# A change to a kernel

A Trainium2 kernel in raw Bass. Each change is traced through the code before it is run; then its result is given, and at the end why.

## The inputs

From the reference program:

~~~python
kernel_name = 'mk_conv_seq_d1_conv_nhwc128_r4_9134ee'
~~~

The reference program's inputs, by name, type and shape:

~~~text
x: float32 [8, 16, 128, 32]
L0_conv_g1: float32 [32]
L0_conv_b1: float32 [32]
L0_conv_qkv_w: float32 [32, 96]
L0_conv_qkv_b: float32 [96]
L0_conv_rpb: float32 [441, 4]
L0_conv_proj_w: float32 [32, 32]
L0_conv_proj_b: float32 [32]
L0_conv_g2: float32 [32]
L0_conv_b2: float32 [32]
L0_conv_fc1_w: float32 [32, 128]
L0_conv_fc1_b: float32 [128]
L0_conv_fc2_w: float32 [128, 32]
L0_conv_fc2_b: float32 [32]
~~~

## The kernel

This version passes the check below. Parts that the changes do not touch are left out, as marked.

~~~python
from contextlib import ExitStack
import concourse.bass as bass
from concourse import mybir
B, H, W, C = 8, 16, 128, 32
HEADS, HD = 4, 8
WH, WW, SHIFT = 4, 32, 2
TOK = WH * WW
GW = W // WW
NG = H // WH
WPI = GW * NG
F = 4 * C
IMG = WPI * C
SCALE = HD ** -0.5
EPS = 1e-5
SLOT_PARTS = ((0, 0, 0, 1, 2, 1), (2, 1, 0, 0, 0, 1))
HIGH, MID, LOW = 0, 1, 2
AUX = 6
NBUF = 3
ROW = GW * 2 * NG * TOK
PAIRS = B * WPI // 2
# ... lines 21 to 38 stand in the diff
        def sb(name, shape, dt=fp32):
            return ctx.enter_context(nc.sbuf_tensor(name, shape, dt))
        def sem(name):
            return ctx.enter_context(nc.semaphore(name))
        def two(name):
            return [sem(name + "0"), sem(name + "1")]
        X = sb("X", [128, B * IMG])
        par = sb("par", [128, NPCOL])
        def P(name):
            lo, hi = PCOL[name]
            return par[:, lo:hi]
# ... lines 50 to 56 left out
        wv = sb("wv_s", [128, 128])
        w1 = sb("w1_s", [128, F])
# ... lines 59 to 61 left out
        pb = sb("pb_full", [128, C])
# ... lines 63 to 79 left out
        yT = sb("yT", [128, 2, 512])
        yT2 = sb("yT2", [128, B, 512])
        va = sb("va", [128, 2, 16 + WPI * HEADS * 32])
# ... lines 83 to 89 stand in the diff
        m_tok = sb("m_tok", [128, 512])
        xT = sb("xT", [128, 512])
        res = sb("res", [128, 2, IMG])
        hT = [t[:, 2, :].bitcast(fp32) for t in (q_rows, k_rows)]
        def psum(name, cols):
            return ctx.enter_context(nc.psum_tensor(name, [128, cols], fp32))
# ... lines 96 to 102 stand in the diff
            return ps2 if j in (1, 3) else ps1
        def mlp_home(m, lo):
            return (pav, pch)[m % 2] if m < B - 1 else (Q1 if lo else Q0)
        d_x = [sem(f"d_x{b}") for b in range(B)]
        d_par, d_reli, d_relj = two("d_par"), sem("d_reli"), sem("d_relj")
        d_relraw, d_relscr = sem("d_relraw"), sem("d_relscr")
        d_aux = [sem(f"d_aux{i}") for i in range(NBUF)]
        d_scr = [sem("d_scr_hi"), sem("d_scr_mid"), sem("d_scr_lo")]
        d_first, d_aux_first = sem("d_first"), sem("d_aux_first")
        sel_zero, sel_ready, sel_done = sem("sel_zero"), sem("sel_ready"), sem("sel_done")
        q_first, k_first, k_last, lo_first = sem("q_first"), sem("k_first"), sem("k_last"), sem("lo_first")
        d_qk = [sem(f"d_qk{i}") for i in range(NBUF)]
        d_m = two("d_m")
        d_out = two("d_out")
        zero_q = [sem(f"zero_q{i}") for i in range(NBUF)]
        zero_k = [sem(f"zero_k{i}") for i in range(NBUF)]
        zero_ready, va_ready, half_ready = sem("zero_ready"), sem("va_ready"), sem("half_ready")
        w_ready, b_ps, b_ready, pb_ps, pb_ready = (sem("w_ready"), sem("b_ps"), sem("b_ready"), sem("pb_ps"),
                                                   sem("pb_ready"))
        ident_ready, reli_ready = sem("ident_ready"), sem("reli_ready")
        relj_hi, relj_rest, relj_mid, relj_low = sem("relj_hi"), sem("relj_rest"), sem("relj_mid"), sem("relj_low")
        sum_done, mean_done, xc_done, sq_done = two("sum_done"), two("mean_done"), two("xc_done"), two("sq_done")
        vsum_done, var_done, rstd_done, yn_done = two("vsum_done"), two("var_done"), two("rstd_done"), two("yn_done")
        yTp_done = two("yTp_done")
        yT_done, yT2_done, xpb_done, xmb_done = sem("yT_done"), sem("yT2_done"), sem("xpb_done"), sem("xmb_done")
        qk_done, hi_done, rest_done = sem("qk_done"), sem("hi_done"), sem("rest_done")
        mid_done, lo_done, vp_done, va_done = sem("mid_done"), sem("lo_done"), sem("vp_done"), sem("va_done")
        s1_done, max_done, mT_done = sem("s1_done"), sem("max_done"), sem("mT_done")
# ... lines 131 to 136 stand in the diff
        mtok_done, res_done, xT_done = sem("mtok_done"), sem("res_done"), sem("xT_done")
        rel_raw, rel_rest = prob[:, 2, 0:512], prob[:, 3, 0:512]
        block = ctx.enter_context(nc.Block())
        def after(eng, s, count):
            if count > 0:
                eng.wait_ge(s, count)
        def first_norm(n):
            return (1, 0) if n == 1 else (0, max(n - 1, 0))
        def second_norm(m):
            return 1, m + 1
        def img(b):
            return X[:, b * IMG:(b + 1) * IMG]
        def per_window(t):
            return t.rearrange("p (n c) -> p n c", c=C)
# ... lines 151 to 154 left out
        def gather_first(eng, part, qk):
            eng.wait_ge(d_scr[part], 16)
            eng.wait_ge((zero_q, zero_k)[qk][0], 1)
            for s in range(6):
                if SLOT_PARTS[qk][s] == part:
                    dst = (q_rows, k_rows)[qk][s:128:8, 0, :].rearrange("p (a n) -> p a n", n=512)
                    src = scratch[0, part].rearrange("u a k e n -> k e (u a) n")[qk]
                    eng.dma_start(dst[:, 4:8], src[:, 4:8]).then_inc(d_first, 16)
        def window_rows(P_, hh, wi):
            at = ((P_ % PPI // 2 * 2 + hh) * NG + 2 * (P_ % 2) + wi) * TOK
# ... lines 165 to 167 left out
        def gather(eng, n, part, qk):
            eng.wait_ge(d_scr[part], 16 * (n + 1))
            if n >= NBUF:
                eng.wait_ge(s2_done, PPI * (n - NBUF + 1))
            else:
                eng.wait_ge((zero_q, zero_k)[qk][n], 1)
            for s in range(6):
                if SLOT_PARTS[qk][s] == part:
                    dst = (q_rows, k_rows)[qk][s:128:8, n % NBUF, :].rearrange("p (a n) -> p a n", n=512)
                    src = scratch[n % 2, part].rearrange("u a k e n -> k e (u a) n")[qk]
                    eng.dma_start(dst, src).then_inc(d_qk[n % NBUF], 16)
# ... lines 179 to 185 left out
        def first_scores(p, place):
            if place == "end":
                return () if p in (5, 6) else range(p + LEAD + (p > 6), min(p + LEAD + 1 + (p > 6), PAIRS))
            return {(5, "scores"): (9,), (6, "bias"): (10,), (7, "values"): (11,)}.get((p, place), ())
        def first_maxima(p):
            return [j for place in ("values", "bias", "scores", "end") for j in first_scores(p, place)]
# ... lines 192 to 197 stand in the diff
            return p in (2, 4)
        @block.sync
        def _(sp):
            sp.dma_start(img(0), x[:, 0:IMG]).then_inc(d_x[0], 16)
            sp.dma_start(img(1), x[:, IMG:2 * IMG]).then_inc(d_x[1], 16)
            sp.dma_start(par[:, PSPLIT:], params[:, PSPLIT:]).then_inc(d_par[1], 16)
            sp.dma_start(prob[:, 2, 0:512], rel_j_in).then_inc(d_relraw, 16)
            sp.dma_start(img(2), x[:, 2 * IMG:3 * IMG]).then_inc(d_x[2], 16)
            sp.dma_start(prob[:, 0, 0:512], rel_i_in).then_inc(d_reli, 16)
            sp.dma_start(aux_first[:].bitcast(fp32),
                         aux_in.rearrange("k j n -> (k j) n")[:, 0:ROW // 4].rearrange("r (a n) -> a r n", n=256)) \
                .then_inc(d_aux_first, 16)
            def aux_rows(i):
                lo = 0 if i else ROW // 2
                sp.wait_ge(zero_q[i], 1)
                sp.dma_start(q_rows[AUX:128:8, i, lo:].bitcast(fp32), aux_in[0, :, lo // 2:]).then_inc(d_aux[i], 16)
                sp.wait_ge(zero_k[i], 1)
                sp.dma_start(k_rows[AUX:128:8, i, lo:].bitcast(fp32), aux_in[1, :, lo // 2:]).then_inc(d_aux[i], 16)
# ... lines 216 to 218 left out
            for part in range(3):
                sp.wait_ge((relj_hi, relj_mid, relj_low)[part], 1)
                sp.dma_start(rel_scratch[part].rearrange("j c n -> c j n"), rel_parts[:, part, :]).then_inc(d_relscr, 16)
            def scatter(n, part):
# ... lines 223 to 226 left out
                sp.wait_ge((hi_done, mid_done, lo_done)[part], low_parts(n, 1) if part == LOW else 2 * n + 2)
                sp.dma_start(scratch[n % 2, part].rearrange("u a k e n -> (a k e) u n"),
                             parts[:, n % 2, part, :, :]).then_inc(d_scr[part], 16)
            def clear_max(n):
                sp.wait_ge(s2_done, PPI * (n - NBUF + 1))
                dst = q_rows[AUX:128:32, n % NBUF, :].bitcast(fp32)
                sp.dma_start(dst, aux_in[0, 0:1, :].to_broadcast([4, ROW // 2])).then_inc(d_qk[n % NBUF], 16)
            def send_max(k):
                b, wx = k // GW, k % GW
# ... lines 236 to 241 stand in the diff
                             parts[:, 0, part, 1, :]).then_inc(d_scr[part], 16)
            scatter_first(HIGH)
            sp.wait_ge(d_relscr, 48)
            sp.dma_start(rel_j[0:96].rearrange("p c e h n -> p (c e h n)"),
                         rel_scratch.rearrange("a j c n -> (a j) (c n)")).then_inc(d_relj, 16)
# ... lines 247 to 252 left out
            for p in range(FIRST, PAIRS):
                b, s = p // PPI, p % PPI
# ... lines 255 to 261 left out
                if p == 0:
                    scatter(1, LOW)
                    gather(sp, 1, HIGH, 1)
# ... lines 265 to 270 stand in the diff
                    sp.dma_start(img(b + 4), x[:, (b + 4) * IMG:(b + 5) * IMG]).then_inc(d_x[b + 4], 16)
                if 2 <= n < B:
                    if s == 3:
# ... lines 274 to 298 left out
        def _(pool):
# ... lines 300 to 311 left out
            for qk in range(2):
                lo = PCOL["id3"][0] + 16 * qk
                for part in range(4):
                    at = [i for i in range(7) if (SLOT_PARTS[qk] + (3,))[i] == part]
# ... lines 316 to 319 left out
            def mean_of(t):
                i, seq = t
                pool.wait_ge(sum_done[i], seq + 1)
                after(pool, xc_done[i], seq)
                pool.tensor_scalar(mean[:, i, :], ssum[:, i, :], 1.0 / C, None, ALU.mult).then_inc(mean_done[i], 1)
            def variance_of(t):
                i, seq = t
                pool.wait_ge(vsum_done[i], seq + 1)
                after(pool, rstd_done[i], seq)
                pool.tensor_scalar(var[:, i, :], vsum[:, i, :], 1.0 / C, EPS, ALU.mult, ALU.add).then_inc(var_done[i], 1)
            def center(t, n):
                i, seq = t
                pool.wait_ge(mean_done[i], seq + 1)
                after(pool, yn_done[i], seq)
                pool.tensor_tensor(per_window(xc[:, i, :]), per_window(img(n)),
                                   mean[:, i, :].unsqueeze(2).to_broadcast([128, WPI, C]),
                                   ALU.subtract).then_inc(xc_done[i], 1)
            def power(t):
                i, seq = t
                pool.wait_ge(var_done[i], seq + 1)
                after(pool, yn_done[i], seq)
                pool.tensor_tensor(rstd[:, i, :], var[:, i, :], neghalf[:], ALU.pow).then_inc(rstd_done[i], 1)
            def scale(t):
                i, seq = t
                pool.wait_ge(rstd_done[i], seq + 1)
                pool.wait_ge(xc_done[i], seq + 1)
                if i == 1 and seq:
                    after(pool, yT2_done, seq - 1)
                else:
                    after(pool, yTp_done[i], seq)
                pool.tensor_tensor(per_window(yn[:, i, :]), per_window(xc[:, i, :]),
                                   rstd[:, i, :].unsqueeze(2).to_broadcast([128, WPI, C]),
                                   ALU.mult).then_inc(yn_done[i], 1)
# ... lines 353 to 358 left out
            def square(t):
                i, seq = t
                pool.wait_ge(xc_done[i], seq + 1)
                pool.wait_ge(vsum_done[i], seq)
                pool.tensor_tensor(sq[:, i, :], xc[:, i, :], xc[:, i, :], ALU.mult).then_inc(sq_done[i], 1)
# ... lines 364 to 367 left out
            def add_proj_bias(b):
                pool.wait_ge(pb_ready, 1)
                pool.wait_ge(xc_done[first_norm(b)[0]], first_norm(b)[1] + 1)
                pool.tensor_tensor(per_window(img(b)), per_window(img(b)),
                                   pb[:].unsqueeze(1).to_broadcast([128, WPI, C]), ALU.add).then_inc(xpb_done, 1)
            def add_mlp_bias(m):
                pool.wait_ge(xc_done[1], m + 2)
                pool.tensor_tensor(per_window(img(m)), per_window(img(m)),
                                   P("fc2b").unsqueeze(1).to_broadcast([128, WPI, C]), ALU.add).then_inc(xmb_done, 1)
            power(first_norm(0))
            power(first_norm(1))
            pool.wait_ge(yn_done[1], 1)
            center(first_norm(2), 2)
# ... lines 381 to 383 left out
            power(first_norm(2))
            scale(first_norm(2))
# ... lines 386 to 389 left out
            values_home(1)
            for p in range(0, PAIRS + 1):
                b, s = p // PPI, p % PPI
# ... lines 393 to 402 stand in the diff
                if s == 2 and n < B:
# ... lines 404 to 422 stand in the diff
            power(second_norm(B - 1))
            scale(second_norm(B - 1))
            add_mlp_bias(B - 1)
        @block.vector
        def _(dve):
            dve.memset(zero[:], 0.0).then_inc(zero_ready, 1)
            dve.memset(k_rows[:, 0, ROW // 2:].bitcast(fp32), 0.0).then_inc(zero_k[0], 1)
            def sums(t, n):
                i, seq = t
                after(dve, xc_done[i], seq)
                dve.tensor_reduce(ssum[:, i, :], per_window(img(n)), AX.X, ALU.add).then_inc(sum_done[i], 1)
            def means(t, n):
                i, seq = t
                sums(t, n)
                dve.wait_ge(sum_done[i], seq + 1)
                dve.tensor_scalar(mean[:, i, :], ssum[:, i, :], 1.0 / C, None, ALU.mult).then_inc(mean_done[i], 1)
            def square_sums(t):
                i, seq = t
                dve.wait_ge(sq_done[i], seq + 1)
                after(dve, rstd_done[i], seq)
                dve.tensor_reduce(vsum[:, i, :], per_window(sq[:, i, :]), AX.X, ALU.add).then_inc(vsum_done[i], 1)
            def variances(t):
# ... lines 445 to 447 left out
                dve.tensor_scalar(var[:, i, :], vsum[:, i, :], 1.0 / C, EPS, ALU.mult, ALU.add).then_inc(var_done[i], 1)
            def center(t, n):
                i, seq = t
                dve.wait_ge(mean_done[i], seq + 1)
                after(dve, yn_done[i], seq)
                dve.tensor_tensor(per_window(xc[:, i, :]), per_window(img(n)),
                                  mean[:, i, :].unsqueeze(2).to_broadcast([128, WPI, C]),
                                  ALU.subtract).then_inc(xc_done[i], 1)
            def scale(t):
                i, seq = t
                if i == 1 and seq:
                    after(dve, yT2_done, seq - 1)
                dve.wait_ge(rstd_done[i], seq + 1)
                dve.tensor_tensor(per_window(yn[:, i, :]), per_window(xc[:, i, :]),
                                  rstd[:, i, :].unsqueeze(2).to_broadcast([128, WPI, C]),
                                  ALU.mult).then_inc(yn_done[i], 1)
            def remainder(n, i, src):
# ... lines 465 to 470 left out
                dve.scalar_tensor_tensor(rest[:, u, :], src, qk_bias[:], parts[:, n % 2, HIGH, u, :],
                                         ALU.add, ALU.subtract).then_inc(rest_done, 1)
            def row_max(j):
                k = j // 2
                dve.wait_ge(s1_done, j + 1)
                if j % 2 == 0:
                    after(dve, mT_done, k - 1)
# ... lines 478 to 498 stand in the diff
                after(dve, res_done, m)
                dve.transpose(m_tok[:, lo:hi], mlp_home(m, lo)[:, lo:hi]).then_inc(mtok_done, 1)
            def add_residual(m, lo=0, hi=512):
                dve.wait_ge(mtok_done, m + 1 + lo // 256)
                dve.wait_ge(xmb_done, m + 1)
                after(dve, d_out[m % 2], 16 * (m // 2))
                dve.tensor_tensor(res[:, m % 2, lo:hi], m_tok[:, lo:hi], img(m)[:, lo:hi], ALU.add).then_inc(res_done, 1)
            def channels_second(m):
                i, seq = second_norm(m)
                dve.wait_ge(yn_done[i], seq + 1)
                dve.transpose(yT2[:, m, :], yn[:, i, :]).then_inc(yT2_done, 1)
            def square(t):
                i, seq = t
                dve.wait_ge(xc_done[i], seq + 1)
                after(dve, vsum_done[i], seq)
                dve.tensor_tensor(sq[:, i, :], xc[:, i, :], xc[:, i, :], ALU.mult).then_inc(sq_done[i], 1)
# ... lines 515 to 518 left out
            dve.tensor_tensor(wqk_c[:], P("wqk"), P("colscale"), ALU.mult).then_inc(w_ready, 1)
            dve.wait_ge(w_ready, 1)
            dve.tensor_scalar(wqk[:], wqk_c[:], P("g1"), None, ALU.mult).then_inc(w_ready, 1)
# ... lines 522 to 533 left out
            dve.tensor_copy(b1wide[:], P("b1").to_broadcast([128, 128])).then_inc(w_ready, 1)
            dve.tensor_scalar(wv[:], P("wv"), P("g1"), None, ALU.mult).then_inc(w_ready, 1)
            dve.tensor_scalar(w1[:], P("w1"), P("g2"), None, ALU.mult).then_inc(w_ready, 1)
# ... lines 537 to 545 left out
            dve.tensor_scalar(v_bias[:], Q0[:, 0:128], P("vb"), None, ALU.add).then_inc(b_ready, 1)
# ... lines 547 to 550 left out
            dve.tensor_tensor(f_bias[:], Q0[:, 128:129], P("fc1b"), ALU.add).then_inc(b_ready, 1)
            dve.wait_ge(pb_ps, 1)
            dve.tensor_tensor(pb[:], Q0[:, 256:256 + C], P("pb"), ALU.add).then_inc(pb_ready, 1)
# ... lines 554 to 556 left out
            dve.tensor_copy(k_rows[:, 0, 1024:1536], pch[:]).then_inc(k_first, 1)
# ... lines 558 to 560 left out
            row_max(2)
            row_max(3)
            remainder(1, 0, pav[:])
# ... lines 564 to 596 stand in the diff
                    row_max(j)
                if s == 4 and b == B - 1:
                    dve.wait_ge(x2_done, 2 * b)
                    means(second_norm(b - 1), b - 1)
                    center(second_norm(b - 1), b - 1)
                    square(second_norm(b - 1))
                    variances(second_norm(b - 1))
            add_attention(OCTETS - 2)
            channels_second(B - 2)
            copy_oT(OCTETS - 1)
            normalize(OCTETS - 1)
            copy_onT(OCTETS - 1)
            mlp_tokens(0)
            add_attention(OCTETS - 1)
            dve.wait_ge(x2_done, OCTETS)
# ... lines 612 to 631 left out
        def _(act):
            def square(t):
                i, seq = t
                act.wait_ge(xc_done[i], seq + 1)
                after(act, vsum_done[i], seq)
                act.activation(sq[:, i, :], xc[:, i, :], ACT.Square).then_inc(sq_done[i], 1)
            def copy_yT(n, src):
# ... lines 639 to 641 left out
                act.activation(yT[:, n % 2, :], src, ACT.Copy).then_inc(yT_done, 1)
# ... lines 643 to 647 left out
            def middle_part(n, i):
                act.wait_ge(rest_done, 2 * n + i + 1)
                after(act, d_scr[MID], 16 * (n - 1))
                act.activation(parts[:, n % 2, MID, slot(n, i), :], rest[:, slot(n, i), :], ACT.Copy).then_inc(mid_done, 1)
            def values(n):
# ... lines 653 to 655 left out
                src = pq[:].rearrange("p (u x) -> p u x", u=2)[:, :, 0:256].rearrange("p u (i c) -> p u i c", c=HD)
                act.activation(dst, src, ACT.Copy).then_inc(va_done, 1)
            def max_rows(k):
                act.wait_ge(mT_done, k + 1)
                after(act, d_m[k % 2], 16 * (k // 2))
                act.activation(m_rows[:, k % 2, :], Q1[0:32, 0:TOK], ACT.Copy).then_inc(mrow_done, 1)
# ... lines 662 to 670 left out
            act.dma_start(par[:, 0:PSPLIT], params[:, 0:PSPLIT]).then_inc(d_par[0], 16)
            act.wait_ge(zero_ready, 1)
            act.activation(k_rows[:, 1, :].bitcast(fp32), zero[:].to_broadcast([128, ROW // 2]),
                           ACT.Copy).then_inc(zero_k[1], 1)
            act.activation(q_rows[:, 1, :].bitcast(fp32), zero[:].to_broadcast([128, ROW // 2]),
                           ACT.Copy).then_inc(zero_q[1], 1)
            square(first_norm(0))
            act.wait_ge(d_par[0], 16)
            act.activation(ident_b[:], P("ident"), ACT.Copy).then_inc(ident_ready, 1)
            square(first_norm(1))
            act.wait_ge(d_par[1], 16)
            act.activation(id3_b[:], P("id3"), ACT.Copy).then_inc(ident_ready, 1)
            act.wait_ge(d_relraw, 16)
            act.activation(rel_parts[:, HIGH, :], rel_raw, ACT.Copy).then_inc(relj_hi, 1)
            copy_yT(0, Q0)
            act.wait_ge(relj_rest, 1)
            act.activation(rel_parts[:, MID, :], rel_rest, ACT.Copy).then_inc(relj_mid, 1)
            act.wait_ge(d_reli, 16)
            act.activation(rel_i[:].rearrange("p e h n -> p (e h n)"), prob[:, 0, 0:512],
                           ACT.Copy).then_inc(reli_ready, 1)
# ... lines 691 to 697 left out
            act.activation(q_rows[:, 0, 0:1024], ps1[:], ACT.Copy).then_inc(q_first, 1)
            act.wait_ge(sel_done, 2)
            act.activation(k_rows[:, 0, 1536:2048], pav[:], ACT.Copy).then_inc(k_last, 1)
            act.activation(q_rows[:, 0, 1024:2048], pq[:], ACT.Copy).then_inc(q_first, 1)
            square(first_norm(2))
            gather_first(act, MID, 0)
            gather_first(act, MID, 1)
            for p in range(FIRST, PAIRS):
                b, s = p // PPI, p % PPI
                n = b + 2
                if p >= 0 and n < B:
                    if s == 0:
                        copy_yT(n, Q1 if b else Q0)
                    if s == 1:
# ... lines 712 to 721 stand in the diff
                        act.wait_ge(va_ready, 4)
                    values(b + 1)
# ... lines 724 to 737 stand in the diff
                    middle_part(n, s // 2)
                if p == -1:
                    act.wait_ge(va_ready, 2)
                    values(0)
                    high_part(1, 0, pav[:])
                    high_part(1, 1, pch[:])
                    middle_part(1, 0)
# ... lines 745 to 752 stand in the diff
                    gelu(m, 1)
            act.wait_ge(fc1_done, 2 * B)
            for lo in (0, 256):
                dst = hT[(B - 1) % 2][:, 1024:2048].rearrange("p (w n) -> p w n", n=512)[:, :, lo:lo + 256]
                src = FC1[(2 * B - 1) % 3][:].rearrange("p (w n) -> p w n", n=512)[:, :, lo:lo + 256]
                act.activation(dst, src, ACT.Gelu, bias=f_bias[:]).then_inc(gelu_done, 1)
        @block.tensor
        def _(pe):
            def transpose_first(n, dst):
                i, seq = first_norm(n)
                pe.wait_ge(yn_done[i], seq + 1)
                for g in range(NG):
                    mm = pe.transpose(dst[:, 128 * g:128 * (g + 1)], yn[:, i, 128 * g:128 * (g + 1)], P("ident"))
# ... lines 766 to 779 stand in the diff
                        at = 128 * g + 64 * c
                        for u in range(2):
                            rows = slice(64 * u, 64 * (u + 1))
                            mm = pe.matmul((Q1, Q0)[u][64 * c:64 * (c + 1), 64 * g:64 * (g + 1)],
                                           yT[rows, n % 2, at:at + 64], wv[rows, rows], start=True, stop=True)
                mm.then_inc(vp_done, 1)
            def transpose_max(k):
                pe.wait_ge(mmid_done, k + 1)
                if k:
                    pe.wait_ge(mrow_done, k)
                    pe.wait_ge(va_done, min((2 * k + 1) // PPI + 1, B))
# ... lines 791 to 812 left out
            def scores_s1(j):
# ... lines 814 to 824 left out
                for hh in range(2):
                    for wi in range(2):
                        rows = window_rows(j, hh, wi)
                        at = 256 * hh + 128 * wi
                        for c in range(2):
                            half = slice(rows.start + 64 * c, rows.start + 64 * (c + 1))
                            for e in range(2):
                                mm = pe.matmul(home[64 * c:64 * (c + 1), 512 * e + at:512 * e + at + TOK],
# ... lines 833 to 835 left out
                mm.then_inc(s1_done, 1)
# ... lines 837 to 847 left out
            def scores_s2(j):
# ... lines 849 to 851 left out
                for hh in range(2):
                    for wi in range(2):
                        rows = window_rows(j, hh, wi)
                        at = 256 * hh + 128 * wi
                        for c in range(2):
                            half = slice(rows.start + 64 * c, rows.start + 64 * (c + 1))
                            for e in range(2):
                                mm = pe.matmul(ps2[64 * c:64 * (c + 1), 512 * e + at:512 * e + at + TOK],
# ... lines 860 to 863 left out
            def weighted_values(j):
# ... lines 865 to 872 left out
                for wi in range(2):
                    g, wx = 2 * (j % 2) + wi, j % PPI // 2
                    for h in range(HEADS):
                        at = 16 * (1 - wi) + (((wx // 2 * NG + g) * 2 + wx % 2) * HEADS + h) * 32
                        src = (h % 2) * 512 + (h // 2) * 256 + wi * 128
                        mm = pe.matmul(pav[32 * h:32 * (h + 1), 128 * (j % 4):128 * (j % 4 + 1)],
# ... lines 879 to 881 left out
            def fc1(m):
# ... lines 883 to 892 left out
                for wx in range(GW):
                    bank = FC1[(2 * m + wx // 2) % 3][:, 512 * (wx % 2):512 * (wx % 2 + 1)]
                    mm = pe.matmul(bank, w1[32 * wx:32 * (wx + 1), :], yT2[32 * wx:32 * (wx + 1), m, :], start=True,
# ... lines 896 to 898 left out
            def fc2_last():
# ... lines 900 to 902 left out
                for half in range(2):
                    lo, hi = 256 * half, 256 * (half + 1)
                    pe.wait_ge(gelu_done, 2 * B + half)
                    for wx in range(GW):
                        mm = pe.matmul(mlp_home(B - 1, lo)[32 * wx:32 * (wx + 1), lo:hi], P("w2"),
                                       hT[(B - 1) % 2][:, 512 * wx + lo:512 * wx + hi], start=False, stop=True)
                    mm.then_inc(fc2_done, 1)
            def fc2(m):
                pe.wait_ge(gelu_done, 2 * m + (2 if m < B - 1 else 0))
                if m == 0:
                    pe.wait_ge(oT_done, OCTETS)
                elif m == 1:
                    pe.wait_ge(x2_done, OCTETS)
# ... lines 916 to 920 left out
                for lo, hi in parts_of:
                    for wx in range(GW):
                        mm = pe.matmul(mlp_home(m, lo)[32 * wx:32 * (wx + 1), lo:hi], P("w2"),
                                       hT[m % 2][:, 512 * wx + lo:512 * wx + hi], start=True, stop=True)
                    mm.then_inc(fc2_done, 1)
            pe.wait_ge(w_ready, 1)
            mm = pe.matmul(ps1[:, 0:1], wqk_c[0:64, :], P("b1")[0:64, :], start=True, stop=True)
            mm.then_inc(b_ps, 1)
# ... lines 929 to 931 left out
            def select_rows(blocks, homes, spare=0):
                for part in (3, HIGH, MID, LOW):
# ... lines 934 to 936 left out
                    if part < 3:
                        pe.wait_ge((hi_done, mid_done, lo_first)[part], 1)
                    for qk in range(2):
                        for i, a in enumerate(blocks):
                            rows = slice(32 * a, 32 * a + 32)
                            src = aux_first[rows, :] if part == 3 else parts[rows, 0, part, 0, :]
                            mm = pe.matmul(homes[qk][i], sel[rows, qk, part, :], src, start=part == 3, stop=part == LOW)
                mm.then_inc(sel_done, 1)
# ... lines 945 to 952 left out
            pe.matmul(Q0[:, 0:128], P("wv"), b1wide[:], start=True, stop=True)
            pe.matmul(Q0[:, 128:129], P("w1")[0:32, :], P("b2")[0:32, :], start=True, stop=True).then_inc(b_ps, 1)
# ... lines 955 to 959 left out
            pe.matmul(Q0[:, 256:256 + C], v_bias[:], P("wpb"), start=True, stop=True).then_inc(pb_ps, 1)
# ... lines 961 to 965 left out
            select_rows((2, 3), ((Q1, Q0), (pch[:], pav[:])))
            pe.wait_ge(reli_ready, 1)
# ... lines 968 to 1002 stand in the diff
                n = b + 2
                def first_ahead(place):
# ... lines 1005 to 1013 stand in the diff
                        pe.wait_ge(va_done, n - 1)
                        pe.wait_ge(mrow_done, p // 2 + 1)
                        transpose_first(n, Q1)
# ... lines 1017 to 1023 stand in the diff
                        pe.wait_ge(rest_done, 2 * n + 2)
                    project_v(b + 1)
                if p > 6 and p % 2 == 0 and (p + 2) // 2 < GROUPS and not rows_behind_bias(p):
# ... lines 1027 to 1031 left out
                if p == -3:
                    pe.wait_ge(q_first, 2)
                    keep_busy(3, Q0[:, 0:128])
                if p == -1:
                    project_v(0)
                if 0 <= p - AV_LAG < PAIRS:
# ... lines 1038 to 1081 left out
def _pack(p):
# ... lines 1083 to 1087 left out
    def part(name):
        lo, hi = PCOL[name]
        return a[:, lo:hi]
# ... lines 1091 to 1093 left out
    scale = np.tile(np.repeat([SCALE, 1.0], 16), 4).astype(np.float32)
    put("qks", scale[:, None])
    put("colscale", scale[None, :])
    put("vb", np.tile(p["qkv_b"][2 * C:], GW)[:, None])
# ... lines 1098 to 1100 left out
    put("w1", np.tile(p["fc1_w"], (GW, 1)))
    put("w2", p["fc2_w"])
    put("id3", np.tile(np.eye(32, dtype=np.float32), (4, 1)))
    wqk, wv, wp, qkb = part("wqk"), part("wv"), part("wp"), part("qkb")
    part("wpb")[0:C] = p["proj_w"]
    for hh in range(2):
        heads = [2 * hh + e for e in range(2)]
        for qk in range(2):
            cols = np.concatenate([C * qk + HD * h + np.arange(HD) for h in heads])
            for wx in range(GW):
                at = 64 * (wx % 2) + 32 * hh + 16 * qk
                wqk[C * wx:C * (wx + 1), at:at + 16] = p["qkv_w"][:, cols]
                qkb[at:at + 16, 0] = p["qkv_b"][cols]
    for wx in range(GW):
        wv[C * wx:C * (wx + 1), C * wx:C * (wx + 1)] = p["qkv_w"][:, 2 * C:]
    for gp in range(2):
        for h in range(HEADS):
# ... lines 1118 to 1123 stand in the diff
    t = rpb.T.reshape(2, 2, 2 * WH - 1, 2 * WW - 1)
    y, xx = np.divmod(np.arange(TOK), WW)
    dy, dx = y[:, None] - y[None, :] + WH - 1, xx[:, None] - xx[None, :] + WW - 1
# ... lines 1127 to 1130 left out
def _aux():
    import numpy as np
    y, xx = np.divmod(np.arange(TOK), WW)
    below, right = y >= WH - SHIFT, xx >= WW - SHIFT
    q = np.zeros((16, GW, 2, NG, TOK), np.float32)
    k = np.zeros((16, GW, 2, NG, TOK), np.float32)
# ... lines 1137 to 1148 left out
    return np.ascontiguousarray(packed.astype(np.uint32)).view(np.float32)
def kernel(**inputs):
# ... lines 1151 to 1155 left out
    arrays = {"x_tok": _to_tokens(p["x"]), "params": _pack(p), "bias_i": rel_i, "bias_j": rel_j, "aux_rows": _aux()}
    nc = bacc.Bacc("TRN2", target_bir_lowering=False, num_devices=1)
    ins = [nc.dram_tensor(k, v.shape, mybir.dt.float32, kind="ExternalInput").ap() for k, v in arrays.items()]
# ... lines 1159 to 1164 stand in the diff
~~~

## The check

Each version is built for the chip and then run in the instruction-level simulator with its race detector on. The run must end, and the outputs must be finite and agree with the reference within bounds. A version can fail by a data race, a semaphore race, a deadlock, NaN or inf, wrong values, a read of memory that it has not written, or a refusal by the build. The simulator fills memory that was never written with NaN and refuses most reads of bytes that still belong to an earlier tile.

## Change 1, to the kernel above

~~~diff
--- before.py
+++ after.py
@@ -21,18 +21,19 @@
 PPI = WPI // 2
 GROUPS = PAIRS // 2
 OCTETS = PAIRS // 4
+BY_ROWS = 11
 LEAD = 4
 AV_LAG = 2
 NPROB = 4
 _WIDTHS = dict(g1=1, b1=1, qkb=1, qks=1, colscale=128, wqk=128, ident=128, id3=32,
-               g2=1, b2=1, fc1b=1, fc2b=C, vb=1, wv=128, wp=128, wpb=C, pb=C, w1=F, w2=C)
+               g2=1, b2=1, fc1b=1, fc2b=C, vb=1, wv=128, wp=128, wpr=64, wpb=C, pb=C, w1=F, w2=C)
 PCOL, _at = {}, 0
 for _n, _w in _WIDTHS.items():
     PCOL[_n] = (_at, _at + _w)
     _at += _w
 NPCOL = _at
 PSPLIT = PCOL["g2"][0]
-def swin_kernel(nc, x, params, rel_i_in, rel_j_in, aux_in, scratch, rel_scratch, out):
+def swin_kernel(nc, x, params, rel_i_in, rel_j_in, aux_in, scratch, rel_scratch, sum_scratch, out):
     fp32, bf16 = mybir.dt.float32, mybir.dt.bfloat16
     ALU, ACT, AX = mybir.AluOpType, mybir.ActivationFunctionType, mybir.AxisListType
     with ExitStack() as ctx:
@@ -83,7 +84,11 @@
         m_parts = sb("m_parts", [128, 2, 32])
         m_rows = sb("m_rows", [32, 2, TOK], bf16)
         prob = sb("prob", [128, NPROB, 1024])
-        oT = sb("oT", [128, 512])
+        oT = sb("oT", [128, 2, 512])
+        sums_col = sb("sums_col", [128, 2, 32])
+        rec_col = sb("rec_col", [128, 2, 32])
+        rec_wide = sb("rec_wide", [128, 2, 512])
+        scaled = sb("scaled", [128, 512])
         rec = sb("rec", [128, 32])
         onorm = sb("onorm", [128, 256])
         onT = sb("onT", [128, 256])
@@ -96,7 +101,6 @@
         ps1, ps2, pqc = psum("ps1", 1024), psum("ps2", 1024), psum("pq", 1536)
         pav = psum("pav", 512)
         pq, pch = pqc[:, 0:1024], pqc[:, 1024:1536]
-        po = pqc[:, 512:1536].rearrange("p (g x) -> p g x", g=NG)[:, :, 0:2 * C]
         Q1, Q0 = pq[:, 0:512], pq[:, 512:1024]
         FC1 = (ps1, pq, ps2)
         def first_home(j):
@@ -131,6 +135,8 @@
         mmid_done, mrow_done = sem("mmid_done"), sem("mrow_done")
         s2_done, exp_done, av_done = sem("s2_done"), sem("exp_done"), sem("av_done")
         oT_done, otok_done, rec_done, on_done = sem("oT_done"), sem("otok_done"), sem("rec_done"), sem("on_done")
+        d_sums, d_recs, d_wide = two("d_sums"), two("d_recs"), two("d_wide")
+        rcol_done, scaled_done = sem("rcol_done"), sem("scaled_done")
         onTp_done, onT_done, proj_done, x2_done = (sem("onTp_done"), sem("onT_done"), sem("proj_done"),
                                                    sem("x2_done"))
         fc1_done, gelu_done, fc2_done = sem("fc1_done"), sem("gelu_done"), sem("fc2_done")
@@ -192,6 +198,13 @@
         def middles(p):
             odd = [j for j in first_maxima(p - 1) if j % 2 == 1] if p - 1 >= 0 else []
             return [j // 2 for j in odd]
+        def second_begin(m):
+            return PPI * (m + 2) if 2 * m + 1 < BY_ROWS else PPI * (m + 1) + 4
+        def second_due(p, steps):
+            return [m for m in range(B - 2) if p - second_begin(m) == steps]
+        def octet_at(p, steps, rows):
+            q, r = divmod(p - steps, 4)
+            return r == 0 and (0 <= q < BY_ROWS if rows else BY_ROWS <= q < OCTETS)
         def rows_behind_bias(p):
             return p in (-2, 0, 6) or p > 0 and p % PPI == 0 and p // PPI + 2 < B
         def late_rows(p):
@@ -236,6 +249,15 @@
                 sp.wait_ge(mrow_done, k + 1)
                 sp.dma_start(q_rows[AUX:128:32, b % NBUF, wx * 1024:(wx + 1) * 1024],
                              m_rows[:, k % 2, :]).then_inc(d_m[k % 2], 16)
+            def write_recs(q):
+                sp.wait_ge(rcol_done, q + 1)
+                after(sp, d_wide[q % 2], 16 * (q // 2))
+                sp.dma_start(sum_scratch[q % 2], rec_col[:, q % 2, :]).then_inc(d_recs[q % 2], 16)
+            def spread_recs(q):
+                sp.wait_ge(d_recs[q % 2], 16 * (q // 2 + 1))
+                after(sp, scaled_done, q - 1)
+                sp.dma_start(rec_wide[:, q % 2, :],
+                             sum_scratch[q % 2].unsqueeze(1).to_broadcast([8, 16, 512])).then_inc(d_wide[q % 2], 16)
             def scatter_first(part):
                 sp.wait_ge((hi_done, mid_done, lo_done)[part], low_parts(0, 1) if part == LOW else 2)
                 sp.dma_start(scratch[0, part, 1].rearrange("a k e n -> (a k e) n"),
@@ -265,6 +287,10 @@
                     gather(sp, 1, MID, 0)
                     gather(sp, 1, LOW, 0)
                     gather(sp, 1, LOW, 1)
+                if octet_at(p, 7, True):
+                    write_recs((p - 7) // 4)
+                if octet_at(p, 8, True):
+                    spread_recs((p - 8) // 4)
                 if p == 3:
                     aux_rows(2)
                 if s == (1 if b else 3) and b + 4 < B:
@@ -393,10 +419,6 @@
                 n = b + 2
                 for k in middles(p):
                     middle_max(k)
-                if s == 0 and 0 <= b - 2 < B - 2:
-                    scale(second_norm(b - 2))
-                if s == 1 and 0 <= b - 2 < B - 2:
-                    add_mlp_bias(b - 2)
                 if s == 1 and b + 3 < B:
                     mean_of(first_norm(b + 3))
                     center(first_norm(b + 3), b + 3)
@@ -404,19 +426,24 @@
                     low_part(n, 0)
                 if s == 2 and b < B:
                     add_proj_bias(b)
-                if s == 4 and 0 <= b - 1 < B - 2:
-                    mean_of(second_norm(b - 1))
-                    center(second_norm(b - 1), b - 1)
+                for m in second_due(p, 3):
+                    variance_of(second_norm(m))
+                    power(second_norm(m))
                 if s == 4 and n < B:
                     low_part(n, 1)
+                for m in second_due(p, 4):
+                    scale(second_norm(m))
+                for m in second_due(p, 0):
+                    mean_of(second_norm(m))
+                    center(second_norm(m), m)
                 if s == 5 and b + 3 < B:
                     variance_of(first_norm(b + 3))
                     power(first_norm(b + 3))
                     scale(first_norm(b + 3))
-                if s == 7 and 0 <= b - 1 < B:
-                    if b - 1 < B - 2:
-                        variance_of(second_norm(b - 1))
-                    power(second_norm(b - 1))
+                for m in second_due(p, 7 if p < PAIRS - PPI else 5):
+                    add_mlp_bias(m)
+                if p == PAIRS - 1:
+                    power(second_norm(B - 2))
                 if p == PAIRS:
                     add_mlp_bias(B - 2)
             square(second_norm(B - 1))
@@ -478,21 +505,28 @@
                 dst = full_max(k).rearrange("p e (a g) -> p e a g", g=NG)[:, :, :, 2 * (j % 2):2 * (j % 2) + 2]
                 dve.tensor_reduce(dst, first_home(j)[:].rearrange("p (a u n) -> p a u n", u=2, n=TOK), AX.X, ALU.max,
                                   negate=True).then_inc(max_done, 1)
+            def invert_sums(q):
+                dve.wait_ge(d_sums[q % 2], 16 * (q // 2 + 1))
+                after(dve, d_recs[q % 2], 16 * (q // 2))
+                dve.reciprocal(rec_col[:, q % 2, :], sums_col[:, q % 2, :]).then_inc(rcol_done, 1)
+            def scale_values(q):
+                dve.wait_ge(d_wide[q % 2], 16 * (q // 2 + 1))
+                after(dve, proj_done, q)
+                dve.tensor_tensor(scaled[:], oT[:, q % 2, :], rec_wide[:, q % 2, :], ALU.mult).then_inc(scaled_done, 1)
             def normalize(q):
-                dve.wait_ge(otok_done, q + 1)
+                r = q - BY_ROWS
+                dve.wait_ge(otok_done, r + 1)
                 o = pch[:].rearrange("p (n c) -> p n c", c=16)
-                after(dve, on_done, q)
+                after(dve, on_done, r)
                 dve.reciprocal(rec[:].unsqueeze(2), o[:, :, HD:HD + 1]).then_inc(rec_done, 1)
-                dve.wait_ge(rec_done, q + 1)
+                dve.wait_ge(rec_done, r + 1)
                 dve.tensor_tensor(onorm[:].rearrange("p (n d) -> p n d", d=HD), o[:, :, 0:HD],
                                   rec[:].unsqueeze(2).to_broadcast([128, 32, HD]), ALU.mult).then_inc(on_done, 1)
             def add_attention(q):
                 dve.wait_ge(proj_done, q + 1)
                 dve.wait_ge(xpb_done, q // 2 + 1)
                 xs = img(q // 2).rearrange("p (g t c) -> p t g c", g=NG, t=GW)[:, 2 * (q % 2):2 * (q % 2) + 2]
-                src = po.rearrange("p g (t c) -> p t g c", c=C)
-                if q >= OCTETS - 2:
-                    src = pch[:, 0:256].rearrange("p (t g c) -> p t g c", t=2, g=NG)
+                src = (Q0 if q < BY_ROWS else pch)[:, 0:256].rearrange("p (t g c) -> p t g c", t=2, g=NG)
                 dve.tensor_tensor(xs, xs, src, ALU.add).then_inc(x2_done, 1)
             def mlp_tokens(m, lo=0, hi=512):
                 dve.wait_ge(fc2_done, m + 1 + lo // 256)
@@ -564,33 +598,39 @@
             remainder(1, 1, pch[:])
             def copy_oT(q):
                 dve.wait_ge(av_done, 4 * q + 4)
-                dve.wait_ge(otok_done, q)
-                dve.tensor_copy(oT[:], pav[:]).then_inc(oT_done, 1)
+                dve.wait_ge(otok_done, q - 1 - BY_ROWS)
+                dve.tensor_copy(oT[:, q % 2, :], pav[:]).then_inc(oT_done, 1)
             def copy_onT(q):
-                dve.wait_ge(onTp_done, q + 1)
+                dve.wait_ge(onTp_done, q - BY_ROWS + 1)
                 dve.wait_ge(proj_done, q)
                 dve.tensor_copy(onT[:], pch[:, 0:256]).then_inc(onT_done, 1)
             for p in range(PAIRS):
                 b, s = p // PPI, p % PPI
                 n = b + 2
-                if p % 4 == 0 and 0 <= (p - 8) // 4 < OCTETS:
+                if octet_at(p, 12, True):
+                    add_attention((p - 12) // 4)
+                if octet_at(p, 8, False):
                     add_attention((p - 8) // 4)
+                if octet_at(p, 7, True):
+                    invert_sums((p - 7) // 4)
+                if octet_at(p, 11, True):
+                    scale_values((p - 11) // 4)
                 if s == 0 and 3 <= b + 3 < B:
                     dve.wait_ge(d_x[b + 3], 16)
                     sums(first_norm(b + 3), b + 3)
-                if p % 4 == 2 and 0 <= (p - 6) // 4 < OCTETS:
+                if octet_at(p, 6, False):
                     normalize((p - 6) // 4)
                 if p >= 0 and n < B and s in (1, 3):
                     remainder(n, s // 2, (Q1, Q0)[s // 2])
-                if s == 6 and 0 <= b - 2 < B - 2:
-                    channels_second(b - 2)
-                if s == 4 and 0 <= b - 1 < B - 2:
-                    dve.wait_ge(x2_done, 2 * b)
-                    sums(second_norm(b - 1), b - 1)
+                for m in second_due(p, 7):
+                    channels_second(m)
+                for m in second_due(p, 0):
+                    dve.wait_ge(x2_done, 2 * m + 2)
+                    sums(second_norm(m), m)
                 if s == 5 and 3 <= b + 3 < B:
                     square_sums(first_norm(b + 3))
-                if s == 7 and 0 <= b - 1 < B - 2:
-                    square_sums(second_norm(b - 1))
+                for m in second_due(p, 3):
+                    square_sums(second_norm(m))
                 if s == 7 and b == B - 1:
                     scale(second_norm(b - 1))
                 for j in first_maxima(p):
@@ -712,10 +752,10 @@
                         high_part(n, 0, Q1)
                     if s == 2:
                         high_part(n, 1, Q0)
-                if p % 4 == 3 and 0 <= (p - 7) // 4 < OCTETS:
+                if octet_at(p, 7, False):
                     q = (p - 7) // 4
-                    act.wait_ge(onTp_done, q + 1)
-                    after(act, proj_done, q)
+                    act.wait_ge(onTp_done, q - BY_ROWS + 1)
+                    act.wait_ge(proj_done, q)
                     act.activation(onT[:], pch[:, 0:256], ACT.Copy).then_inc(onT_done, 1)
                 if s == 5 and 1 <= b + 1 < B:
                     if b == 0:
@@ -724,14 +764,22 @@
                 if p % 4 == 1 and 0 <= (p - 5) // 4 < OCTETS:
                     q = (p - 5) // 4
                     act.wait_ge(av_done, 4 * q + 4)
-                    after(act, otok_done, q)
-                    act.activation(oT[:], pav[:], ACT.Copy).then_inc(oT_done, 1)
+                    if q - 2 < BY_ROWS:
+                        after(act, scaled_done, q - 1)
+                    else:
+                        act.wait_ge(otok_done, q - 1 - BY_ROWS)
+                    act.activation(oT[:, q % 2, :], pav[:], ACT.Copy).then_inc(oT_done, 1)
                 if p % 2 == 0 and 0 <= (p + 2) // 2 < GROUPS and not late_rows(p):
                     max_rows((p + 2) // 2)
                 if 0 <= p < PAIRS:
                     exponential(p)
                 if late_rows(p):
                     max_rows((p + 2) // 2)
+                if octet_at(p, 5, True):
+                    q = (p - 5) // 4
+                    act.wait_ge(oT_done, q + 1)
+                    after(act, rcol_done, q - 1)
+                    act.dma_start(sums_col[:, q % 2, :], oT[HD:128:16, q % 2, :]).then_inc(d_sums[q % 2], 16)
                 if p == 0:
                     gather(act, 1, MID, 1)
                 if p >= 0 and n < B and s in (1, 3):
@@ -745,8 +793,8 @@
                     middle_part(1, 1)
                 if s == 3 and 3 <= b + 3 < B:
                     square(first_norm(b + 3))
-                if s == 5 and 0 <= b - 1 < B - 2:
-                    square(second_norm(b - 1))
+                for m in second_due(p, 1):
+                    square(second_norm(m))
             for m in range(B):
                 gelu(m, 0)
                 if m < B - 1:
@@ -766,14 +814,14 @@
                 mm.then_inc(yTp_done[i], 1)
             def project_qk(n, banks):
                 pe.wait_ge(yT_done, n + 1)
-                after(pe, x2_done, 2 * n - 5)
+                after(pe, x2_done, min(2 * n - 6, BY_ROWS))
                 for c in range(2):
                     for u in range(2):
                         rows, cols = slice(64 * u, 64 * (u + 1)), slice(64 * c, 64 * (c + 1))
                         mm = pe.matmul(banks[u][cols, :], wqk[rows, cols], yT[rows, n % 2, :], start=True, stop=True)
                 mm.then_inc(qk_done, 1)
             def project_v(n):
-                after(pe, x2_done, 2 * n - 2)
+                after(pe, x2_done, min(2 * n - 3, BY_ROWS))
                 pe.wait_ge(mrow_done, max(PPI * n // 2, 1))
                 for g in range(NG):
                     for c in range(2):
@@ -968,35 +1016,34 @@
             pe.wait_ge(ident_ready, 1)
             def tokens_first(q):
                 pe.wait_ge(oT_done, q + 1)
-                after(pe, x2_done, q)
+                if q > BY_ROWS:
+                    pe.wait_ge(x2_done, q)
                 for u in range(4):
-                    mm = pe.transpose(pch[:, 128 * u:128 * (u + 1)], oT[:, 128 * u:128 * (u + 1)], P("ident"))
+                    mm = pe.transpose(pch[:, 128 * u:128 * (u + 1)], oT[:, q % 2, 128 * u:128 * (u + 1)], P("ident"))
                 mm.then_inc(otok_done, 1)
             def channels_first(q):
-                pe.wait_ge(on_done, q + 1)
+                pe.wait_ge(on_done, q - BY_ROWS + 1)
                 for t in range(2):
                     mm = pe.transpose(pch[:, 128 * t:128 * (t + 1)], onorm[:, 128 * t:128 * (t + 1)], P("ident"))
                 mm.then_inc(onTp_done, 1)
-            def project_out(q):
-                pe.wait_ge(onT_done, q + 1)
-                if q >= OCTETS - 2:
-                    for t in range(2):
-                        mm = pe.matmul(pch[:, 128 * t:128 * (t + 1)], onT[:, 128 * t:128 * (t + 1)], P("wp"),
-                                       start=True, stop=True)
-                    mm.then_inc(proj_done, 1)
-                    return
-                b = q // 2 + 1
-                if q % 2 == 0:
+            def project_rows(q):
+                pe.wait_ge(scaled_done, q + 1)
+                b = (4 * q + 12) // PPI
+                if q % 2 == 1:
                     pe.wait_ge(va_done, min(b + 1, B))
                 elif b + 2 < B:
                     pe.wait_ge(rest_done, 2 * (b + 2) + 2)
+                for j in range(4):
+                    for c in range(4):
+                        at = 128 * j + 32 * c
+                        mm = pe.matmul(Q0[32 * c:32 * (c + 1), 64 * j:64 * (j + 1)], scaled[:, at:at + 32], P("wpr"),
+                                       start=True, stop=True)
+                mm.then_inc(proj_done, 1)
+            def project_out(q):
+                pe.wait_ge(onT_done, q - BY_ROWS + 1)
                 for t in range(2):
-                    for c in range(2):
-                        at = 128 * t + 64 * c
-                        for gp in range(2):
-                            rows = slice(64 * gp, 64 * (gp + 1))
-                            mm = pe.matmul(po[64 * c:64 * (c + 1), 2 * gp:2 * gp + 2, C * t:C * (t + 1)],
-                                           onT[rows, at:at + 64], P("wp")[rows, rows], start=True, stop=True)
+                    mm = pe.matmul(pch[:, 128 * t:128 * (t + 1)], onT[:, 128 * t:128 * (t + 1)], P("wp"),
+                                   start=True, stop=True)
                 mm.then_inc(proj_done, 1)
             for p in range(FIRST, PAIRS):
                 b, s = p // PPI, p % PPI
@@ -1005,9 +1052,11 @@
                     for j in first_scores(p, place) if p >= 0 else ():
                         bias_s1(j)
                         scores_s1(j)
-                if p % 4 == 3 and 0 <= (p - 7) // 4 < OCTETS:
+                if octet_at(p, 7, False):
                     channels_first((p - 7) // 4)
-                if p % 4 == 0 and 0 <= (p - 8) // 4 < OCTETS:
+                if octet_at(p, 12, True):
+                    project_rows((p - 12) // 4)
+                if octet_at(p, 8, False):
                     project_out((p - 8) // 4)
                 if p >= 0 and n < B:
                     if s == 0 and b:
@@ -1017,7 +1066,7 @@
                     if s == 1:
                         pe.wait_ge(mrow_done, (p - 1 + 2) // 2 + 1)
                         project_qk(n, (Q0, Q1))
-                if p % 4 == 2 and 0 <= (p - 6) // 4 < OCTETS:
+                if octet_at(p, 6, False):
                     tokens_first((p - 6) // 4)
                 if s == 5 and 1 <= b + 1 < B:
                     if n < B:
@@ -1118,6 +1167,11 @@
             for wi in range(2):
                 at, g = 64 * gp + 16 * h + 8 * wi, 2 * gp + wi
                 wp[at:at + HD, C * g:C * (g + 1)] = p["proj_w"][HD * h:HD * (h + 1)]
+    wpr = part("wpr")
+    for h in range(HEADS):
+        for wi in range(2):
+            at = 32 * h + 16 * wi
+            wpr[at:at + HD, C * wi:C * (wi + 1)] = p["proj_w"][HD * h:HD * (h + 1)]
     return a
 def _rel(rpb):
     import numpy as np
@@ -1159,6 +1213,7 @@
     scratch = nc.dram_tensor("slots", (2, 3, 2, 4, 2, 16, 512), mybir.dt.bfloat16, kind="Internal").ap()
     out = nc.dram_tensor("y_tok", (TOK, B * IMG), mybir.dt.float32, kind="ExternalOutput").ap()
     rel_scratch = nc.dram_tensor("bias_parts", (3, 32, GW, 512), mybir.dt.bfloat16, kind="Internal").ap()
-    swin_kernel(nc, *ins, scratch, rel_scratch, out)
+    sum_scratch = nc.dram_tensor("value_sums", (2, 8, 512), mybir.dt.float32, kind="Internal").ap()
+    swin_kernel(nc, *ins, scratch, rel_scratch, sum_scratch, out)
     r = run_bass_kernel_spmd(nc, [arrays], core_ids=[0])
     return _from_tokens(r.results[0]["y_tok"])
~~~

### Trace

1. Hunks in order.
- Constants: `BY_ROWS = 11`; column block `wpr` (64) added to `par`, after `g2`; `sum_scratch` added.
- Buffers: `oT` becomes [128,2,512]; `sums_col`, `rec_col`, `rec_wide`, `scaled` are new; `po` (a view of Q0 and pch) is removed.
- Semaphores: `d_sums`, `d_recs`, `d_wide` (two each), `rcol_done`, `scaled_done`.
- Helpers `second_begin`, `second_due`, `octet_at`.
- sync: `write_recs`, `spread_recs` at steps 7 and 8 of an octet.
- gpsimd: the second norm is rescheduled by `second_due`.
- vector: `invert_sums`, `scale_values`; `normalize`, `copy_oT`, `copy_onT` counts are offset by 11; `add_attention` reads Q0 or pch.
- scalar: parity in `oT`, the sums DMA, the moved `square`.
- tensor: `project_rows` into Q0; `project_out` only into pch; x2_done counts changed in `project_qk` and `project_v`.
- Host: `wpr` packing and the `value_sums` DRAM tensor.

2. Layout. `weighted_values` puts head h, window wi at pav rows 32h+16wi+d, the sum at d=8. `oT[HD:128:16]` takes rows 8,24,...,120: 8×512 elements into `sums_col` 128×32, so row r fills partitions 16r..16r+15. Writing `rec_col` to `sum_scratch[q%2]` (8×512) restores that order, and the [8,16,512] broadcast gives partition 16r+i row r, so every value row meets its own reciprocal. Do unequal shapes break a DMA? `send_max` already moves [32,128] into [4,1024], in the same flattened order. Each SBUF side keeps its partitions in dim 0, as the Trainium skill's DMA page requires.

3. Projection. `wpr` has weights at rows 32h+16wi+0..7, columns 32wi, zeros elsewhere. Output for j lands at 64j; with j = 2t+gp the column is 128t+64gp+32wi+c, which is "(t g c)" in `add_attention`. Partitions 32c..32c+31 hold tokens 32c..; each j uses `scaled[:, 128j+32c : +32]`. All of Q0[:,0:256] is written with start=True, one column tile per quadrant. Values agree. `wpr` arrives with the second half of `par`, as `wp` does.

4. Rings. For q:
- ACT copies `oT[q%2]` at p=4q+5 after scaled_done q-1, meaning `scale_values(q-2)` has finished; the sums DMA of q-2 precedes that through d_sums, rcol_done, d_recs, d_wide.
- The sums DMA waits oT_done q+1 and rcol_done q-1.
- `invert_sums` waits d_sums 16(q//2+1), and d_recs 16(q//2) before rewriting `rec_col`.
- `write_recs` waits rcol_done q+1 and d_wide 16(q//2), protecting DRAM.
- `spread_recs` waits d_recs, and scaled_done q-1 protects `rec_wide`.
- `scale_values` waits d_wide, and proj_done q protects `scaled`.

Each parity semaphore has one DMA in flight, because the next is issued only after a consumer of the former. Handover: q=12 waits scaled_done 11; q=13 waits otok_done 1, which is `tokens_first(11)`, the last reader of `oT[1]`; q=15 waits 3. Correct.

5. Q0 reuse. `project_rows(q)` runs at p=4q+12.
- q odd, p=8b: va_done min(b+1,B) covers `values(b)`.
- q even, p=8b+4: rest_done 2(b+2)+2 covers `remainder(b+2,1)`. q=0: p=12, b=1, rest_done 8.
- `project_qk` at 8b+1 follows q=2b-3 and needs x2_done 2b-2 = 2n-6. Matches.
- `project_v(b+1)` at 8b+5 follows q=2b-2 and needs 2b-1 = 2n-3. For p=53 that is 11.

6. Question: at q=10 (p=52, b=6) neither `project_qk` nor the rest_done branch runs, so what orders it after `add_attention(9)`'s read of Q0? It waits only scaled_done 11. At p=48 second_due(48,0) yields m=4, and DVE executes `dve.wait_ge(x2_done, 2 * m + 2)` = 10 before `scale_values(10)` at p=51. So the read has finished before scaled_done 11.

7. Question: ACT at p=51 waits `act.wait_ge(proj_done, q)` = 11, given only by `project_rows(10)` at PE p=52. Does it lock? That call stands first in PE's p=52, ahead of `project_out(11)`, which needs ACT's onT_done. It needs scaled_done 11: DVE p=51, which needs d_wide from sync p=48 and proj_done 10 from PE p=48. ACT is stopped before `exponential(51)`; PE at 51 reaches `weighted_values(49)`, whose probabilities are already made by ACT at p=49. The bodies of the score functions are partly left out, but by the printed pacing nothing in PE's p=51 is tied to ACT's exponential of 51. The cycle is not formed; ACT only stalls.

8. pch path. `tokens_first(11)` at p=50 has no x2 wait, yet pch's earlier use is the prologue, long consumed through rest_done and hi_done. q=12 waits x2_done 12, from `add_attention(11)` at p=52, before p=54. Offsets: `normalize(15)` waits otok_done 5, `copy_onT(15)` onTp_done 5 and proj_done 15. At p=52 both PE and DVE take q=10 before q=11, so counts stay in order.

9. Second norm. Begins: 16,24,32,40,48 and 52. m=4: sums 48, square 49, square_sums and power 51, scale 52, channels 55. m=5: sums at 52 need x2_done 12, just added. On gpsimd at p=52, `scale(4)` stands before `center(5)`, which waits yn_done[1] of 6: given by `scale(4)`. `square(5)` at 53 waits vsum_done 6 (DVE 51). `scale(5)` at 56 waits yT2_done 5 (DVE 55). `channels_second(5)` at 59 precedes DVE `scale` of m=6 at 63, which waits yT2_done 6. `power` of m=6 moves to p=63, as before. `add_mlp_bias`: 23,31,39,47,55, then 57, then 64: each m once, after its xc_done.

10. Sync stalls in `write_recs(q)` at 4q+7 until DVE's 4q+7. DVE there depends on scores issued by PE one step earlier, whose gathers belong to earlier blocks; the exact places of the gathers are partly left out. No cycle appears in printed lines.

11. Operands: `project_rows` takes SBUF fp32 in and writes PSUM; the DVE multiply has both inputs in SBUF at partition 0; ACT may issue DMA. Growth is about 9 KiB per partition; the total cannot be formed from the printed lines.

12. Weighing: no fault followed through. The riskiest new access is the rewrite of Q0 by `project_rows(10)`, closed by DVE's x2_done wait of 10 at p=48; next is the forward wait of ACT at p=51, satisfied by PE's order at p=52. The forecast is a pass, with the remaining risk in unseen waits.

Verdict before the run: it passes the check (chance of passing: 81 in 100).

### Result

The version passed the check.

## Why change 1 passed

A near version deadlocked:

~~~text
DeadlockException: Deadlock detected!
simulate(): machine quiescent with 8 timeline(s) still parked — deadlock:
  Core 0: PL waits for DVE, DVE waits for PE, PE waits for PL.
  Core 0: PL is stuck at I-838 (TensorTensor, kernel.py:360): yn_done1 (Sem171) is 5 and must be >= 6. DVE I-1378 (TensorTensor, kernel.py:488) would add 1, but comes 32 instructions after I-1326, where DVE is stuck; 3 more instructions would add to it.
  Core 0: DVE is stuck at I-1326 (TensorReduce, kernel.py:506): s1_done (Sem185) is 59 and must be >= 60. PE I-5950 (Matmult, kernel.py:880) would add 1, but comes 55 instructions after I-5891, where PE is stuck; 4 more instructions would add to it.
[cut]
~~~

From that version to this one:

~~~diff
--- before.py
+++ after.py
@@ -420,7 +420,4 @@
                 for k in middles(p):
                     middle_max(k)
-                for m in second_due(p, 0):
-                    mean_of(second_norm(m))
-                    center(second_norm(m), m)
                 if s == 1 and b + 3 < B:
                     mean_of(first_norm(b + 3))
@@ -437,4 +434,7 @@
                 for m in second_due(p, 4):
                     scale(second_norm(m))
+                for m in second_due(p, 0):
+                    mean_of(second_norm(m))
+                    center(second_norm(m), m)
                 if s == 5 and b + 3 < B:
                     variance_of(first_norm(b + 3))
~~~

At p = 52 `second_due(52, 4)` gives m = 4 (begin 48) and `second_due(52, 0)` gives m = 5 (begin 52), because `2 * m + 1 < BY_ROWS` turns false at m = 5 and shortens the spacing to four steps. Both run on Pool. `center(second_norm(5), 5)` executes `after(pool, yn_done[i], seq)` with i = 1, seq = 6, since it rewrites `xc[:, 1, :]`. Before p = 52, `yn_done[1]` stands at 5: `first_norm(1)` and m = 0 to 3. The sixth increment is `scale(second_norm(4))`. Here the loop `second_due(p, 4)` stands before `second_due(p, 0)`, so the increment is issued first.

The near version had the two loops in the other order. Its message shows this: PL stuck with `yn_done1` 5, needing 6. The increment it needs lies behind the blocked instruction on the same in-order queue (the Trainium skill calls the GpSimdE queue strict FIFO). The named DVE increment is likely `scale` for m = 6 at p = 63; the three others are then Pool's scales for m = 4, 5 and 7. DVE waits for PE at `s1_done` 60, and PE for PL, likely through a later `middle_max`; the message cuts off PE's wait.

The rule comes from the code's counts and order, confirmed by the message.

The trace in hindsight. The forecast was right. Step 9 decided it: at p = 52 "`scale(4)` stands before `center(5)`, which waits yn_done[1] of 6: given by `scale(4)`", exactly the order that the near version lacked. Step 12 ranked the Q0 rewrite as riskiest, while the near run broke at step 9's place. Steps 7 and 10 leaned on left-out score and gather code, and step 11 on an unformed space total; the pass settles these doubts for the build and the simulator, not for a chip.

To carry over. When a change shortens the spacing of a software pipeline on one in-order engine, find the trip where two stages of neighbouring items fall in the same step, and check that the stage releasing the shared buffer is issued before the stage that waits for it.
